# A change to a kernel

A Trainium2 kernel in Tile for eight cores. Each change is traced through the code before it is run; then its result is given, and at the end why.

## The inputs

From the reference program:

~~~python
kernel_name = 'mk_conv_preact_d2_conv_nchw32_4fd965'
def setup_float32(seed: int = 0):
    np.random.seed(seed)
    _w = jnp.asarray
    def _rec_inputs():
        import jax
        import jax.numpy as jnp
        _gk = jax.random.key(0)
        x = -0.00033 + 1 * jax.random.normal(jax.random.fold_in(_gk, 1), (8, 32, 252, 252), jnp.float32)
        return x
    x = _rec_inputs()
    def _L0_conv_setup():
        import jax, jax.numpy as jnp
        import numpy as np
        key = jax.random.key(0)
        k1, k2 = jax.random.split(key)
        x = jax.random.normal(k1, (8, 32, 252, 252), dtype=jnp.float32)
        weight = jax.random.normal(k2, (32, 32, 5, 5), dtype=jnp.float32)
        return {'x': x, 'weight': weight}
    _L0_conv_all = _L0_conv_setup()
    _L0_conv_in = {k: v for k, v in _L0_conv_all.items() if k in ('weight', )}
    del _L0_conv_all
    def _L1_conv_setup():
        import jax, jax.numpy as jnp
        import numpy as np
        key = jax.random.key(0)
        k1, k2 = jax.random.split(key)
        x = jax.random.normal(k1, (8, 32, 252, 252), dtype=jnp.float32)
        weight = jax.random.normal(k2, (32, 32, 5, 5), dtype=jnp.float32)
        return {'x': x, 'weight': weight}
    _L1_conv_all = _L1_conv_setup()
    _L1_conv_in = {k: v for k, v in _L1_conv_all.items() if k in ('weight', )}
    del _L1_conv_all
    return {
        "x": x,
        "L0_conv_weight": _L0_conv_in["weight"],
        "L1_conv_weight": _L1_conv_in["weight"],
    }
def setup_inputs():
    return {k: jnp.asarray(v).astype(jnp.bfloat16) for k, v in setup_float32(0).items()}
~~~

## The kernel

This version passes the check below.

~~~python
import numpy as np
import concourse.bass as bass
import concourse.tile as tile
from concourse import mybir
from concourse.libnrt import (
    PhysicalAddress,
    get_dma_mask_from_physical,
    logical_to_physical_core_id,
)
BF = mybir.dt.bfloat16
F32 = mybir.dt.float32
ALU = mybir.AluOpType
ACTF = mybir.ActivationFunctionType
GROUPS = [list(range(8))]
NIMG, C, H, W = 8, 32, 252, 252
EPS = 1e-5
TAPS = (0, 1, 2, 4, 3)
def input_shard_spec():
    return {}
def _tables():
    selm = np.zeros((8, 128, 2, 3, 16), np.float32)
    for k in range(8):
        for layer, off in ((0, -2), (1, -1)):
            for s in range(4):
                for c in range(32):
                    p = s * 32 + c
                    selm[k, p, layer, 0, c // 2] = 1.0
                    selm[k, p, layer, 1, c // 2] = -1.0 if 32 * k + off + s < 0 else 0.0
                    selm[k, p, layer, 2, c // 2] = 1.0 if 32 * k + off + 28 + s < H else 0.0
    sel2 = np.zeros((128, 16), np.float32)
    for p in range(128):
        sel2[p, (p % 32) // 2] = 1.0 / (2 * H * W)
    eq = np.zeros((2, 2, 128), np.float32)
    eq[0, 0] = 1.0
    eq[1, 1] = 1.0
    ident = np.tile(np.eye(32, dtype=np.float32), (1, 4))
    idm = np.zeros((128, 4, 128), np.float32)
    for o in range(32):
        for r in range(4):
            for s in range(4):
                a = 1.0 if s == r + 1 else 0.0
                b = 1.0 if (s == 0 and r == 3) else 0.0
                for m, v in enumerate((a, (a + b) / 2, (a - b) / 2, b)):
                    idm[s * 32 + o, m, r * 32 + o] = v
    core = np.zeros((8, 128, 2), np.int32)
    core[0, :, 0] = 1
    core[7, :, 1] = 1
    return selm, sel2, eq, ident, idm, core
def kernel(tc, ins, outs):
    nc = tc.nc
    x, w0, w1 = ins["x"], ins["L0_conv_weight"], ins["L1_conv_weight"]
    out = outs[0]
    Pool, SP = mybir.EngineType.Pool, mybir.EngineType.SP
    selm_np, sel2_np, eq_np, ident_np, idm_np, core_np = _tables()
    d_selm = nc.inline_tensor(selm_np.reshape(8, 128, 96))
    d_sel2 = nc.inline_tensor(sel2_np)
    d_eq = nc.inline_tensor(eq_np)
    d_ident = nc.inline_tensor(ident_np)
    d_idm = nc.inline_tensor(idm_np)
    d_core = nc.inline_tensor(core_np)
    from contextlib import ExitStack
    with ExitStack() as es:
        cst = es.enter_context(tc.sbuf_pool(name="cst", bufs=1))
        tp = es.enter_context(tc.sbuf_pool(name="tp", bufs=2))
        vp = es.enter_context(tc.sbuf_pool(name="vp", bufs=2))
        wp = es.enter_context(tc.sbuf_pool(name="wp", bufs=3))
        ep = es.enter_context(tc.sbuf_pool(name="ep", bufs=2))
        jp = es.enter_context(tc.sbuf_pool(name="jp", bufs=1))
        op = es.enter_context(tc.sbuf_pool(name="op", bufs=2))
        sp = es.enter_context(tc.sbuf_pool(name="sp", bufs=3))
        rb = es.enter_context(tc.sbuf_pool(name="rb", bufs=2))
        ps = es.enter_context(tc.psum_pool(name="ps", bufs=6))
        ps2 = es.enter_context(tc.psum_pool(name="ps2", bufs=2))
        dr = es.enter_context(tc.tile_pool(name="dr", bufs=3, space=bass.MemoryType.DRAM))
        es.enter_context(tc.manual_schedule())
        wraw = cst.tile([32, 2, 800], BF, name="wraw")
        ident_f = cst.tile([32, 128], F32, name="ident_f")
        idm_f = cst.tile([128, 4, 128], F32, name="idm_f")
        sel2 = cst.tile([128, 1, 16], F32, name="sel2")
        eq = cst.tile([2, 2, 128], F32, name="eq")
        selm = cst.tile([128, 2, 3, 16], F32, name="selm")
        corem = cst.tile([128, 2], mybir.dt.int32, name="corem")
        warm = cst.tile([128, 1], F32, name="warm")
        nc.vector.memset(warm[:], 1.0)
        nc.scalar.dma_start(out=ident_f[:], in_=d_ident[:, :])
        nc.scalar.dma_start(out=wraw[:, 0, :], in_=w0[:, :, :, :].rearrange("o i a b -> o (i a b)"))
        nc.scalar.activation(warm[:], warm[:], ACTF.Sqrt)
        xt = cst.tile([128, NIMG, 10, 256], BF, name="xt")
        regs = {}
        def on(eng):
            if eng.engine not in regs:
                pid = eng.partition_id()
                regs[eng.engine] = (pid, eng.snap(pid * 32), eng.snap(pid // 7), eng.snap((7 - pid) // 7))
            return regs[eng.engine]
        xf = x[:, :, :, :].rearrange("b c h w -> b c (h w)")
        def load_interior(b, s, eng):
            k32 = on(eng)[1]
            sh = 4 if s == 3 else 0
            src = xf[b, :, bass.ds((k32 + 2) * W + (sh - 1), 24 * W)].rearrange("c (j f) -> c j f", f=4 * W)
            o = s * W - sh
            eng.dma_start(out=xt[32 * s : 32 * s + 32, b, 1:7, :], in_=src[:, :, o : o + 256])
        core0 = {(0, 0): 2, (0, 1): 1}
        core7 = {(7, 2): 250, (7, 3): 249, (8, 0): 2, (8, 1): 1, (8, 2): 2, (8, 3): 3, (9, 0): 4, (9, 1): 5, (9, 2): 6, (9, 3): 7}
        def load_edge(b0, b1, j, s, eng):
            _, k32, e7, e0 = on(eng)
            base = 4 * j + s - 2
            full = (j, s) in ((0, 2), (7, 1))
            m, d = (252, 0) if full else (250, 1)
            row = k32 + (base - d + 2 * m)
            if (j, s) in core0:
                row = row + e0 * (core0[(j, s)] - base)
            if (j, s) in core7:
                row = row + e7 * (core7[(j, s)] - base - 224)
            row = row % m + d
            p = slice(32 * s, 32 * s + 32)
            if full:
                eng.dma_start(out=xt[p, b0:b1, j, 1:253], in_=x[b0:b1, :, bass.ds(row, 1), :].rearrange("b c o w -> c (b o) w"))
            else:
                eng.dma_start(out=xt[p, b0:b1, j, :], in_=xf[b0:b1, :, bass.ds(row * W - 1, 256)].rearrange("b c w -> c b w"))
        for s in range(4):
            load_interior(0, s, nc.scalar)
        for j in (0, 7):
            for s in range(4):
                load_edge(0, 2, j, s, nc.scalar if s == 3 else nc.sync)
        nc.gpsimd.dma_start(out=idm_f[:], in_=d_idm[:, :, :])
        nc.gpsimd.dma_start(out=sel2[:, 0, :], in_=d_sel2[:, :])
        nc.gpsimd.dma_start(out=eq[:], in_=d_eq[:, :, :])
        pid = on(nc.sync)[0]
        nc.sync.dma_start(out=selm[:].rearrange("p a b c -> p (a b c)"), in_=d_selm[bass.ds(pid, 1), :, :].rearrange("o p f -> (o p) f"))
        for j in (8, 9):
            for s in range(4):
                load_edge(0, 2, j, s, nc.sync)
        for s in range(4):
            load_interior(1, s, nc.scalar)
        nc.scalar.dma_start(out=wraw[:, 1, :], in_=w1[:, :, :, :].rearrange("o i a b -> o (i a b)"))
        nc.sync.dma_start(out=corem[:], in_=d_core[bass.ds(pid, 1), :, :].rearrange("o p f -> (o p) f"))
        for s in range(4):
            load_interior(2, s, nc.sync)
        for j in (0, 7, 8, 9):
            for s in range(4):
                load_edge(2, NIMG, j, s, nc.sync)
        for b in range(3, NIMG):
            for s in range(4):
                load_interior(b, s, nc.sync)
        ident = cst.tile([32, 128], BF, name="ident")
        nc.vector.tensor_copy(ident[:], ident_f[:])
        idm = cst.tile([128, 4, 128], BF, name="idm")
        nc.vector.tensor_copy(idm[:], idm_f[:])
        m16 = cst.tile([128, 2, 128], mybir.dt.int32, name="m16")
        nc.gpsimd.memset(m16[:], 0)
        for q in range(2):
            nc.vector.tensor_scalar(m16[:, q, :], m16[:, q, :], corem[:, q : q + 1], None, ALU.add)
        wb = cst.tile([128, 2, 4, 640], BF, name="wb")
        nc.gpsimd.memset(wb[:, :, 0, :], 0.0)
        nc.gpsimd.memset(wb[:, :, 3, :], 0.0)
        for l in range(2):
            wv = wraw[:, l, :].rearrange("o (i t) -> o i t", t=25)
            ta = ps.tile([128, 512], F32, name="strm")
            tb = ps.tile([128, 512], F32, name="strm")
            for t in range(25):
                src = wv[:, :, (t % 5) * 5 + TAPS[t // 5]]
                dst = ta[0:32, t * 32 : t * 32 + 32] if t < 15 else tb[0:32, (t - 15) * 32 : (t - 15) * 32 + 32]
                nc.tensor.matmul(dst, lhsT=src, rhs=ident[:, 0:32], start=True, stop=True)
            wt = cst.tile([32, 800], BF, name=f"wt{l}")
            nc.vector.tensor_copy(wt[:, 0:480], ta[0:32, 0:480])
            nc.scalar.copy(wt[:, 480:800], tb[0:32, 0:320])
            tc_ = ps.tile([128, 512], F32, name="strm")
            td = ps.tile([128, 512], F32, name="strm")
            nc.tensor.matmul(tc_[:, 0:480], lhsT=ident[:], rhs=wt[:, 0:480], start=True, stop=True)
            nc.tensor.matmul(td[:, 0:320], lhsT=ident[:], rhs=wt[:, 480:800], start=True, stop=True)
            wl = cst.tile([128, 5, 160], BF, name=f"wl{l}")
            nc.vector.tensor_copy(wl[:, 0:3, :], tc_[:, 0:480].rearrange("p (b f) -> p b f", b=3))
            nc.scalar.copy(wl[:, 3:5, :], td[:, 0:320].rearrange("p (b f) -> p b f", b=2))
            for s in range(4):
                p = slice(32 * s, 32 * s + 32)
                na = (s + 1) * 32
                nb = (4 - s) * 32
                wbA = wb[p, l, 0, :].rearrange("p (b f) -> p b f", b=5)
                wbB = wb[p, l, 3, :].rearrange("p (b f) -> p b f", b=5)
                nc.vector.tensor_copy(wbA[:, :, 0:na], wl[p, :, 160 - na : 160])
                nc.vector.tensor_copy(wbB[:, :, 128 - nb : 128], wl[p, :, 0:nb])
            nc.vector.tensor_tensor(wb[:, l, 1, :], wb[:, l, 0, :], wb[:, l, 3, :], ALU.add)
            nc.vector.tensor_tensor(wb[:, l, 2, :], wb[:, l, 0, :], wb[:, l, 3, :], ALU.subtract)
            nc.vector.tensor_scalar(wb[:, l, 1:3, :], wb[:, l, 1:3, :], 0.5, None, ALU.mult)
        def halo(eng, v):
            eng.tensor_copy(v[:, :, 0:1], v[:, :, 2:3])
            eng.tensor_copy(v[:, :, 253:254], v[:, :, 251:252])
            eng.tensor_copy(v[:, :, 254:255], v[:, :, 250:251])
            eng.tensor_copy(v[:, :, 255:256], v[:, :, 3:4])
        stt = cst.tile([128, 2, NIMG, 6, 2], F32, name="stt")
        nc.vector.memset(stt[:], 0.0)
        def square(v, j0, j1, acc):
            junk = jp.tile([128, 7, 252], BF, name="junk")
            nc.scalar.activation(junk[:, 0 : j1 - j0, :], v[:, j0:j1, 1:253], ACTF.Square, accum_out=acc)
        def total(v, j0, j1, acc, eng="act"):
            if eng == "act":
                junk = jp.tile([128, 7, 252], BF, name="junk")
                nc.scalar.activation(junk[:, 0 : j1 - j0, :], v[:, j0:j1, 1:253], ACTF.Copy, accum_out=acc)
            else:
                junk = jp.tile([128, 7, 252], BF, name="junk2")
                nc.vector.tensor_scalar(junk[:, 0 : j1 - j0, :], v[:, j0:j1, 1:253], 1.0, 0.0, ALU.mult, ALU.add, accum_out=acc)
        XREG = ((0, 0), (1, 1), (2, 2))
        YREG = ((0, 0), (1, 0), (2, 0), (3, 0), (4, 2), (5, 1))
        def xstats_part(b, n, eng="act"):
            j0, j1 = ((0, 7), (0, 1), (7, 8))[n]
            square(xt[:, b], j0, j1, stt[:, 0, b, n, 1:2])
            total(xt[:, b], j0, j1, stt[:, 0, b, n, 0:1], eng)
        def send(*which):
            pst = ps2.tile([128, 128], F32, name="pst")
            for q in range(2):
                l, b = which[min(q, len(which) - 1)]
                reg = YREG if l else XREG
                for n, (pair, region) in enumerate(reg):
                    nc.tensor.matmul(
                        pst[0:2, q * 16 : q * 16 + 16],
                        lhsT=stt[:, l, b, pair, :],
                        rhs=selm[:, l, region, :],
                        start=(n == 0),
                        stop=(n == len(reg) - 1),
                    )
            mine = sp.tile([2, 32], F32, name="mine")
            nc.scalar.copy(mine[:], pst[0:2, 0:32])
            every = sp.tile([2, 8, 32], F32, name="every")
            with tc.collective(replica_groups=GROUPS, shared_outs=[every[:]], sems=1, stream="stat") as cc:
                n = cc.remote_dma_broadcast_einops(every[:], mine[:], remote_sem=cc.sems[0], repeat="R p f -> S p R f")
                cc.wait_inc(cc.sems[0], n, acquire=[every[:]])
            return every
        def receive_a(every):
            tot = sp.tile([2, 32], F32, name="tot")
            nc.vector.tensor_reduce(tot[:], every[:].rearrange("q r f -> q f r"), mybir.AxisListType.X, ALU.add)
            return tot
        def receive_bc(tot):
            bc = ps2.tile([128, 128], F32, name="pst")
            for q in range(2):
                nc.tensor.matmul(bc[:, q * 32 : q * 32 + 32], lhsT=eq[:, q, :], rhs=tot[:], start=True, stop=True)
            return bc
        def receive_b(bc):
            tmp = sp.tile([128, 4, 16], F32, name="tmp")
            nc.vector.tensor_tensor(tmp[:], bc[:, 0:64].rearrange("p (a g) -> p a g", g=16), sel2[:].broadcast_to([128, 4, 16]), ALU.mult)
            mv = sp.tile([128, 4], F32, name="mv")
            nc.vector.tensor_reduce(mv[:], tmp[:], mybir.AxisListType.X, ALU.add)
            nsq = sp.tile([128, 2], F32, name="nsq")
            nc.vector.scalar_tensor_tensor(nsq[:], mv[:, 0:2], -1.0, mv[:, 0:2], ALU.mult, ALU.mult)
            nc.vector.tensor_tensor(nsq[:], nsq[:], mv[:, 2:4], ALU.add)
            nc.vector.tensor_scalar(nsq[:], nsq[:], 0.0, EPS, ALU.max, ALU.add)
            nc.scalar.activation(nsq[:], nsq[:], ACTF.Sqrt)
            hl = sp.tile([128, 2, 2], BF, name="hl")
            nc.vector.tensor_copy(hl[:, 0, :], mv[:, 0:2])
            nc.vector.tensor_tensor(hl[:, 1, :], mv[:, 0:2], hl[:, 0, :], ALU.subtract)
            return mv, nsq, hl
        def receive_c(mv, nsq, hl):
            rs = sp.tile([128, 2], F32, name="rs")
            nc.vector.reciprocal(rs[:], nsq[:])
            return [(mv[:, q : q + 1], rs[:, q : q + 1], hl[:, :, q]) for q in range(2)]
        def weights(l, gn):
            ws = wp.tile([128, 4, 640], BF, name="ws")
            nc.vector.tensor_scalar(ws[:, :, 512:640], wb[:, l, :, 512:640], gn[1], None, ALU.mult)
            nc.gpsimd.tensor_tensor(ws[:, :, 512:640], ws[:, :, 512:640], idm[:], ALU.add)
            nc.vector.tensor_scalar(ws[:, :, 0:512], wb[:, l, :, 0:512], gn[1], None, ALU.mult)
            return ws[:].rearrange("p m (b f) -> p m b f", b=5)
        def bias_of(wv, gn):
            bp = ps2.tile([128, 128], F32, name="pst")
            for b in range(5):
                nc.tensor.matmul(bp[:, 0:2], lhsT=wv[:, 1, b, :], rhs=gn[2], start=(b == 0), stop=(b == 4))
            bias = sp.tile([128, 2], F32, name="bias")
            nc.vector.tensor_reduce(bias[:, 1:2], bp[:, 0:2], mybir.AxisListType.X, ALU.add)
            nc.vector.scalar_tensor_tensor(bias[:, 0:1], bias[:, 1:2], -2.0, gn[0], ALU.mult, ALU.add)
            return bias[:, 0:1]
        def product(wv, t, m, t0, nt):
            strm = ps.tile([128, 512], F32, name="strm")
            for b in range(5):
                nc.tensor.matmul(
                    strm[:, 0 : nt * 252],
                    lhsT=wv[:, m, b, :],
                    rhs=t[:, m, t0 : t0 + nt, 4 - TAPS[b] : 256 - TAPS[b]],
                    start=(b == 0),
                    stop=(b == 4),
                )
            return strm[:, 0 : nt * 252].rearrange("p (t w) -> p t w", t=nt)
        def copy_out(s2, nt):
            c2 = ep.tile([128, 2, 252], F32, name="c2")
            nc.scalar.copy(c2[:, 0:nt], s2)
            return c2[:, 0:nt]
        def evac_mid(s1, c2, bias, nt, y1, acc):
            e = ep.tile([128, 2, 252], F32, name="e")
            nc.vector.scalar_tensor_tensor(e[:, 0:nt], c2, bias, s1, ALU.add, ALU.add)
            nc.vector.scalar_tensor_tensor(y1, s1, bias, c2, ALU.add, ALU.subtract, accum_out=acc)
            return e[:, 0:nt]
        def evac_end(st, e, y, acc):
            if acc is None:
                nc.vector.tensor_tensor(y, st, e, ALU.add)
            else:
                nc.vector.scalar_tensor_tensor(y, st, 1.0, e, ALU.mult, ALU.add, accum_out=acc)
        t0s, t1s, ys, w0s, w1s, gn0, gn1 = {}, {}, {}, {}, {}, {}, {}
        def t0_half(b, half, eng):
            v = xt[:, b]
            if half == 0:
                halo(eng, v)
                t0s[b] = tp.tile([128, 4, 3, 256], BF, name="t0")
            t = t0s[b]
            va = v[:, 0:9, :].rearrange("p (t i) w -> p i t w", i=3)
            v0, v1, v2 = va[:, 0], va[:, 1], va[:, 2]
            v3 = v[:, 1:10, :].rearrange("p (t i) w -> p i t w", i=3)[:, 2]
            if half == 0:
                eng.tensor_tensor(t[:, 2], v2, v1, ALU.subtract)
                eng.tensor_tensor(t[:, 1], v1, v2, ALU.add)
            else:
                eng.tensor_tensor(t[:, 0], v0, v2, ALU.subtract)
                eng.tensor_tensor(t[:, 3], v3, v1, ALU.subtract)
        def edges(b):
            y = ys[b]
            halo(nc.vector, y)
            yi = y[:].rearrange("p a b -> p (a b)").bitcast(mybir.dt.int32).rearrange("p (a b) -> p a b", a=9)
            nc.vector.copy_predicated(yi[0:32, 0], m16[64:96, 0, :], yi[64:96, 0])
            nc.vector.copy_predicated(yi[32:64, 7], m16[96:128, 1, :], yi[96:128, 6])
            nc.vector.copy_predicated(yi[64:96, 7], m16[64:96, 1, :], yi[64:96, 6])
            nc.vector.copy_predicated(yi[96:128, 7], m16[32:64, 1, :], yi[32:64, 8])
        def t1_all(b):
            v = ys[b]
            t = tp.tile([128, 4, 3, 256], BF, name="t1")
            t1s[b] = t
            va = v[:, 0:6, :].rearrange("p (t i) w -> p i t w", i=3)
            v0, v1, v2 = va[:, 0], va[:, 1], va[:, 2]
            v3 = v[:, 1:7, :].rearrange("p (t i) w -> p i t w", i=3)[:, 2]
            nc.vector.tensor_tensor(t[:, 2, 0:2], v2, v1, ALU.subtract)
            nc.vector.tensor_tensor(t[:, 1, 0:2], v1, v2, ALU.add)
            nc.vector.tensor_tensor(t[:, 0, 0:2], v0, v2, ALU.subtract)
            nc.vector.tensor_tensor(t[:, 3, 0:2], v3, v1, ALU.subtract)
            nc.vector.tensor_tensor(t[:, 1, 2], v[:, 7], v[:, 7], ALU.add)
            nc.vector.tensor_tensor(t[:, 0, 2], v[:, 6], v[:, 7], ALU.subtract)
            nc.vector.tensor_tensor(t[:, 3, 2], v[:, 8], v[:, 7], ALU.subtract)
        def gather(img, o):
            st = dr.tile([128, 2016], BF, name="st")
            sv = st[:].rearrange("(c q) f -> c (q f)", q=4).rearrange("c (g r w) -> r c g w", r=4, w=252)
            recv = rb.tile([128, 7, 2016], BF, name="recv")
            rq = [recv[32 * q : 32 * q + 32] for q in range(4)]
            sq = st[:].rearrange("(c q) f -> q c f", q=4)
            with tc.collective(replica_groups=GROUPS, shared_outs=[recv[:]], sems=4, stream="rows", alternate_barrier_sems=True) as cc:
                for arm in tc.SwitchCoreId([Pool, SP], n=128):
                    me = arm.logical % 8
                    base = arm.logical - me
                    def ph(r):
                        return logical_to_physical_core_id(base + r, 0, trn_type="TRN2")
                    if me != 0:
                        for g0, g1 in ((0, 6), (6, 8)):
                            for r in range(4):
                                nc.sync.dma_start(out=sv[r][:, g0:g1], in_=o[r * 32 : r * 32 + 32, g0:g1])
                        t = PhysicalAddress.from_phys(ph(0))
                        mask = get_dma_mask_from_physical(arm.pa.phys, ph(0))
                        for q in range(4):
                            cc.remote_dma(rq[q][:, me - 1], sq[q], remote_sem=cc.sems[q], pid=t.pnc, routing_id=t.rid, dma_engine_mask=mask)
                    else:
                        for r in range(4):
                            nc.sync.dma_start(out=out[img, :, 0:32, :].rearrange("c (g r) w -> r c g w", r=4)[r], in_=o[r * 32 : r * 32 + 32])
                        cc.wait_entry_barrier(synchronizes=[recv[:]])
                        tot = sum(bin(get_dma_mask_from_physical(ph(s), ph(0))).count("1") for s in range(1, 8))
                        mid = out[img, :, 32:224, :].rearrange("c (k q h) w -> q c k (h w)", q=4, h=8)
                        last = out[img, :, 224:252, :].rearrange("c h w -> c (h w)")
                        for q in range(4):
                            cc.wait_inc(cc.sems[q], tot, acquire=[rq[q]])
                            n = 2016 if q < 3 else 1008
                            nc.sync.dma_start(out=mid[q], in_=rq[q][:, 0:6])
                            nc.sync.dma_start(out=last[:, 2016 * q : 2016 * q + n], in_=rq[q][:, 6, 0:n])
        def phase_a(a, hooks):
            def hook(name):
                for f in hooks.get(name, ()):
                    f()
            wv, gn, t = w0s[a], gn0[a], t0s[a]
            y = vp.tile([128, 9, 256], BF, name="y")
            ys[a] = y
            yv = y[:].rearrange("p (t i) w -> p i t w", i=3)
            bias = None
            hook("start")
            for ch, (t0, nt) in enumerate(((0, 2), (2, 1))):
                dst = lambda i: yv[:, i, t0 : t0 + nt, 1:253]
                acc = lambda n: stt[:, 1, a, n, 0:1]
                s2 = product(wv, t, 2, t0, nt)
                c2 = copy_out(s2, nt)
                if bias is None:
                    bias = bias_of(wv, gn)
                s1 = product(wv, t, 1, t0, nt)
                e = evac_mid(s1, c2, bias, nt, dst(1), acc((1, 4)[ch]))
                hook(f"m1_{ch}")
                s0 = product(wv, t, 0, t0, nt)
                evac_end(s0, e, dst(0), acc((0, 3)[ch]))
                hook(f"m0_{ch}")
                s3 = product(wv, t, 3, t0, nt)
                evac_end(s3, e, dst(2), acc(2) if ch == 0 else None)
                hook(f"m3_{ch}")
            square(y, 0, 6, stt[:, 1, a, 0, 1:2])
            square(y, 0, 1, stt[:, 1, a, 5, 1:2])
            total(y, 0, 1, stt[:, 1, a, 5, 0:1])
            square(y, 6, 7, stt[:, 1, a, 1, 1:2])
            square(y, 7, 8, stt[:, 1, a, 4, 1:2])
            edges(a)
            hook("end")
        def phase_b(b, hooks):
            def hook(name):
                for f in hooks.get(name, ()):
                    f()
            wv, gn, t = w1s[b], gn1[b], t1s[b]
            o = op.tile([128, 8, 252], BF, name="o")
            ov = o[:, 0:6, :].rearrange("p (t i) w -> p i t w", i=3)
            s2 = product(wv, t, 2, 0, 2)
            c2 = copy_out(s2, 2)
            bias = bias_of(wv, gn)
            s1 = product(wv, t, 1, 0, 2)
            e = evac_mid(s1, c2, bias, 2, ov[:, 1], None)
            hook("m1")
            s0 = product(wv, t, 0, 0, 2)
            evac_end(s0, e, ov[:, 0], None)
            hook("m0")
            s3 = product(wv, t, 3, 0, 2)
            evac_end(s3, e, ov[:, 2], None)
            hook("m3")
            s1 = product(wv, t, 1, 2, 1)
            c1 = ep.tile([128, 2, 252], F32, name="c2")
            nc.scalar.activation(c1[:, 0:1], s1, ACTF.Identity, bias=bias)
            s0 = product(wv, t, 0, 2, 1)
            evac_end(s0, c1[:, 0:1], o[:, 6:7], None)
            s3 = product(wv, t, 3, 2, 1)
            evac_end(s3, c1[:, 0:1], o[:, 7:8], None)
            gather(b, o)
        box = {}
        def do_send(b):
            box[b] = send((1, b), *([(0, b + 2)] if b + 2 < NIMG else []))
        def do_recv_a(b):
            box[b] = receive_a(box[b])
        def do_recv_bc(b):
            box[b] = receive_bc(box[b])
        def do_recv_b(b):
            box[b] = receive_b(box[b])
        def do_recv_c(b):
            got = receive_c(*box[b])
            gn1[b] = got[0]
            w1s[b] = weights(1, gn1[b])
            if b + 2 < NIMG:
                gn0[b + 2] = got[1]
        def do_w0(b):
            if b < NIMG:
                w0s[b] = weights(0, gn0[b])
        def do_t0(b, half):
            if b < NIMG:
                t0_half(b, half, nc.gpsimd)
        def do_xstats(b, parts):
            if b < NIMG:
                for n in parts:
                    xstats_part(b, n)
        for n in range(3):
            xstats_part(0, n, "dve")
        ev0 = send((0, 0))
        t0_half(0, 0, nc.vector)
        t0_half(0, 1, nc.vector)
        for n in range(3):
            xstats_part(1, n, "dve")
        bc0 = receive_bc(receive_a(ev0))
        rb0 = receive_b(bc0)
        (gn0[0], _) = receive_c(*rb0)
        do_w0(0)
        ev1 = send((0, 1))
        t0_half(1, 0, nc.vector)
        t0_half(1, 1, nc.vector)
        def first_recv():
            (gn0[1], _) = receive_c(*receive_b(receive_bc(receive_a(ev1))))
            do_w0(1)
        phase_a(0, {"m3_0": [first_recv, lambda: do_xstats(2, (0, 1, 2))], "end": [lambda: t1_all(0), lambda: do_t0(2, 0), lambda: do_t0(2, 1)]})
        phase_a(
            1,
            {
                "m1_0": [lambda: do_send(0)],
                "m1_1": [lambda: do_recv_a(0), lambda: do_recv_bc(0), lambda: do_recv_b(0)],
                "m0_1": [lambda: do_recv_c(0)],
                "end": [lambda: do_xstats(3, (0, 1, 2))],
            },
        )
        for b in range(NIMG):
            a = b + 1
            if b > 0 and a < NIMG:
                phase_a(
                    a,
                    {
                        "start": [lambda: do_recv_a(b)],
                        "m1_0": [lambda: do_recv_bc(b), lambda: do_recv_b(b)],
                        "m0_0": [lambda: do_recv_c(b), lambda: do_t0(a + 1, 0)],
                    },
                )
            elif b > 0:
                do_recv_a(b)
                do_recv_bc(b)
                do_recv_b(b)
                do_recv_c(b)
            hooks = {}
            if a < NIMG:
                hooks = {
                    "m1": [lambda: do_send(a)] if a > 0 else [],
                    "m0": [lambda: do_w0(b + 2), lambda: do_t0(a + 1, 1) if b > 0 else None, lambda: do_xstats(a + 3, (0, 1)) if b > 0 else None],
                    "m3": [lambda: t1_all(a), lambda: do_xstats(a + 3, (2,)) if b > 0 else None],
                }
            if b == 0:
                hooks["m0"] = [lambda: do_w0(2), lambda: do_xstats(4, (0, 1, 2))]
            phase_b(b, hooks)
~~~

## The check

Each version is built for the chip and then run in the instruction-level simulator with its race detector on. The run must end, and the outputs must be finite and agree with the reference within bounds. A version can fail by a data race, a semaphore race, a deadlock, NaN or inf, wrong values, a read of memory that it has not written, or a refusal by the build. The simulator fills memory that was never written with NaN and refuses most reads of bytes that still belong to an earlier tile. Tile gives a tile its slot at its first write; tiles of one tag take their slots in the order in which the code first writes them, while other ready work may be reordered; a deadlock over slots is found when the kernel is built.

## Change 1, to the kernel above

~~~diff
--- before.py
+++ after.py
@@ -1,3 +1,4 @@
+import ml_dtypes
 import numpy as np
 import concourse.bass as bass
 import concourse.tile as tile
@@ -55,14 +56,14 @@
     d_selm = nc.inline_tensor(selm_np.reshape(8, 128, 96))
     d_sel2 = nc.inline_tensor(sel2_np)
     d_eq = nc.inline_tensor(eq_np)
-    d_ident = nc.inline_tensor(ident_np)
-    d_idm = nc.inline_tensor(idm_np)
+    d_ident = nc.inline_tensor(ident_np.astype(ml_dtypes.bfloat16))
+    d_idm = nc.inline_tensor(idm_np.astype(ml_dtypes.bfloat16))
     d_core = nc.inline_tensor(core_np)
     from contextlib import ExitStack
     with ExitStack() as es:
         cst = es.enter_context(tc.sbuf_pool(name="cst", bufs=1))
         tp = es.enter_context(tc.sbuf_pool(name="tp", bufs=2))
-        vp = es.enter_context(tc.sbuf_pool(name="vp", bufs=2))
+        vp = es.enter_context(tc.sbuf_pool(name="vp", bufs=3))
         wp = es.enter_context(tc.sbuf_pool(name="wp", bufs=3))
         ep = es.enter_context(tc.sbuf_pool(name="ep", bufs=2))
         jp = es.enter_context(tc.sbuf_pool(name="jp", bufs=1))
@@ -74,15 +75,15 @@
         dr = es.enter_context(tc.tile_pool(name="dr", bufs=3, space=bass.MemoryType.DRAM))
         es.enter_context(tc.manual_schedule())
         wraw = cst.tile([32, 2, 800], BF, name="wraw")
-        ident_f = cst.tile([32, 128], F32, name="ident_f")
-        idm_f = cst.tile([128, 4, 128], F32, name="idm_f")
+        ident = cst.tile([32, 128], BF, name="ident")
+        idm = cst.tile([128, 4, 128], BF, name="idm")
         sel2 = cst.tile([128, 1, 16], F32, name="sel2")
         eq = cst.tile([2, 2, 128], F32, name="eq")
         selm = cst.tile([128, 2, 3, 16], F32, name="selm")
         corem = cst.tile([128, 2], mybir.dt.int32, name="corem")
         warm = cst.tile([128, 1], F32, name="warm")
         nc.vector.memset(warm[:], 1.0)
-        nc.scalar.dma_start(out=ident_f[:], in_=d_ident[:, :])
+        nc.scalar.dma_start(out=ident[:], in_=d_ident[:, :])
         nc.scalar.dma_start(out=wraw[:, 0, :], in_=w0[:, :, :, :].rearrange("o i a b -> o (i a b)"))
         nc.scalar.activation(warm[:], warm[:], ACTF.Sqrt)
         xt = cst.tile([128, NIMG, 10, 256], BF, name="xt")
@@ -117,43 +118,44 @@
                 eng.dma_start(out=xt[p, b0:b1, j, 1:253], in_=x[b0:b1, :, bass.ds(row, 1), :].rearrange("b c o w -> c (b o) w"))
             else:
                 eng.dma_start(out=xt[p, b0:b1, j, :], in_=xf[b0:b1, :, bass.ds(row * W - 1, 256)].rearrange("b c w -> c b w"))
-        for s in range(4):
-            load_interior(0, s, nc.scalar)
-        for j in (0, 7):
-            for s in range(4):
-                load_edge(0, 2, j, s, nc.scalar if s == 3 else nc.sync)
-        nc.gpsimd.dma_start(out=idm_f[:], in_=d_idm[:, :, :])
+        nc.gpsimd.dma_start(out=wraw[:, 1, :], in_=w1[:, :, :, :].rearrange("o i a b -> o (i a b)"))
+        nc.gpsimd.dma_start(out=idm[:], in_=d_idm[:, :, :])
         nc.gpsimd.dma_start(out=sel2[:, 0, :], in_=d_sel2[:, :])
         nc.gpsimd.dma_start(out=eq[:], in_=d_eq[:, :, :])
+        for s in range(4):
+            load_interior(0, s, nc.sync)
+        for j, s in ((0, 2), (0, 3), (7, 0), (7, 1), (7, 2), (7, 3)):
+            load_edge(0, 3, j, s, nc.scalar)
+        for j, s in ((0, 0), (0, 1)):
+            load_edge(0, 3, j, s, nc.sync)
         pid = on(nc.sync)[0]
         nc.sync.dma_start(out=selm[:].rearrange("p a b c -> p (a b c)"), in_=d_selm[bass.ds(pid, 1), :, :].rearrange("o p f -> (o p) f"))
+        for s in range(4):
+            load_interior(1, s, nc.sync)
         for j in (8, 9):
             for s in range(4):
-                load_edge(0, 2, j, s, nc.sync)
+                load_edge(0, 3, j, s, nc.sync)
         for s in range(4):
-            load_interior(1, s, nc.scalar)
-        nc.scalar.dma_start(out=wraw[:, 1, :], in_=w1[:, :, :, :].rearrange("o i a b -> o (i a b)"))
+            load_interior(2, s, nc.sync)
         nc.sync.dma_start(out=corem[:], in_=d_core[bass.ds(pid, 1), :, :].rearrange("o p f -> (o p) f"))
         for s in range(4):
-            load_interior(2, s, nc.sync)
+            load_interior(3, s, nc.sync)
         for j in (0, 7, 8, 9):
             for s in range(4):
-                load_edge(2, NIMG, j, s, nc.sync)
-        for b in range(3, NIMG):
+                load_edge(3, NIMG, j, s, nc.sync)
+        for b in range(4, NIMG):
             for s in range(4):
                 load_interior(b, s, nc.sync)
-        ident = cst.tile([32, 128], BF, name="ident")
-        nc.vector.tensor_copy(ident[:], ident_f[:])
-        idm = cst.tile([128, 4, 128], BF, name="idm")
-        nc.vector.tensor_copy(idm[:], idm_f[:])
-        m16 = cst.tile([128, 2, 128], mybir.dt.int32, name="m16")
-        nc.gpsimd.memset(m16[:], 0)
-        for q in range(2):
-            nc.vector.tensor_scalar(m16[:, q, :], m16[:, q, :], corem[:, q : q + 1], None, ALU.add)
         wb = cst.tile([128, 2, 4, 640], BF, name="wb")
         nc.gpsimd.memset(wb[:, :, 0, :], 0.0)
         nc.gpsimd.memset(wb[:, :, 3, :], 0.0)
-        for l in range(2):
+        wl = cst.tile([128, 2, 5, 160], BF, name="wl")
+        def copy_on(eng, dst, src):
+            if eng is nc.scalar:
+                eng.copy(dst, src)
+            else:
+                eng.tensor_copy(dst, src)
+        def spread_weights(l, ea, eb):
             wv = wraw[:, l, :].rearrange("o (i t) -> o i t", t=25)
             ta = ps.tile([128, 512], F32, name="strm")
             tb = ps.tile([128, 512], F32, name="strm")
@@ -162,26 +164,31 @@
                 dst = ta[0:32, t * 32 : t * 32 + 32] if t < 15 else tb[0:32, (t - 15) * 32 : (t - 15) * 32 + 32]
                 nc.tensor.matmul(dst, lhsT=src, rhs=ident[:, 0:32], start=True, stop=True)
             wt = cst.tile([32, 800], BF, name=f"wt{l}")
-            nc.vector.tensor_copy(wt[:, 0:480], ta[0:32, 0:480])
-            nc.scalar.copy(wt[:, 480:800], tb[0:32, 0:320])
+            copy_on(ea, wt[:, 0:480], ta[0:32, 0:480])
+            copy_on(eb, wt[:, 480:800], tb[0:32, 0:320])
             tc_ = ps.tile([128, 512], F32, name="strm")
             td = ps.tile([128, 512], F32, name="strm")
             nc.tensor.matmul(tc_[:, 0:480], lhsT=ident[:], rhs=wt[:, 0:480], start=True, stop=True)
             nc.tensor.matmul(td[:, 0:320], lhsT=ident[:], rhs=wt[:, 480:800], start=True, stop=True)
-            wl = cst.tile([128, 5, 160], BF, name=f"wl{l}")
-            nc.vector.tensor_copy(wl[:, 0:3, :], tc_[:, 0:480].rearrange("p (b f) -> p b f", b=3))
-            nc.scalar.copy(wl[:, 3:5, :], td[:, 0:320].rearrange("p (b f) -> p b f", b=2))
+            copy_on(ea, wl[:, l, 0:3, :], tc_[:, 0:480].rearrange("p (b f) -> p b f", b=3))
+            copy_on(eb, wl[:, l, 3:5, :], td[:, 0:320].rearrange("p (b f) -> p b f", b=2))
+        def place_weights(l, ea, eb):
             for s in range(4):
                 p = slice(32 * s, 32 * s + 32)
                 na = (s + 1) * 32
                 nb = (4 - s) * 32
                 wbA = wb[p, l, 0, :].rearrange("p (b f) -> p b f", b=5)
                 wbB = wb[p, l, 3, :].rearrange("p (b f) -> p b f", b=5)
-                nc.vector.tensor_copy(wbA[:, :, 0:na], wl[p, :, 160 - na : 160])
-                nc.vector.tensor_copy(wbB[:, :, 128 - nb : 128], wl[p, :, 0:nb])
-            nc.vector.tensor_tensor(wb[:, l, 1, :], wb[:, l, 0, :], wb[:, l, 3, :], ALU.add)
-            nc.vector.tensor_tensor(wb[:, l, 2, :], wb[:, l, 0, :], wb[:, l, 3, :], ALU.subtract)
-            nc.vector.tensor_scalar(wb[:, l, 1:3, :], wb[:, l, 1:3, :], 0.5, None, ALU.mult)
+                copy_on(ea, wbA[:, :, 0:na], wl[p, l, :, 160 - na : 160])
+                copy_on(eb, wbB[:, :, 128 - nb : 128], wl[p, l, :, 0:nb])
+            ea.tensor_tensor(wb[:, l, 1, :], wb[:, l, 0, :], wb[:, l, 3, :], ALU.add)
+            ea.tensor_tensor(wb[:, l, 2, :], wb[:, l, 0, :], wb[:, l, 3, :], ALU.subtract)
+            ea.tensor_scalar(wb[:, l, 1:3, :], wb[:, l, 1:3, :], 0.5, None, ALU.mult)
+        m16 = cst.tile([128, 2, 128], mybir.dt.int32, name="m16")
+        nc.gpsimd.memset(m16[:], 0)
+        def core_masks():
+            for q in range(2):
+                nc.vector.tensor_scalar(m16[:, q, :], m16[:, q, :], corem[:, q : q + 1], None, ALU.add)
         def halo(eng, v):
             eng.tensor_copy(v[:, :, 0:1], v[:, :, 2:3])
             eng.tensor_copy(v[:, :, 253:254], v[:, :, 251:252])
@@ -401,6 +408,7 @@
             wv, gn, t = w1s[b], gn1[b], t1s[b]
             o = op.tile([128, 8, 252], BF, name="o")
             ov = o[:, 0:6, :].rearrange("p (t i) w -> p i t w", i=3)
+            hook("start")
             s2 = product(wv, t, 2, 0, 2)
             c2 = copy_out(s2, 2)
             bias = bias_of(wv, gn)
@@ -422,80 +430,133 @@
             evac_end(s3, c1[:, 0:1], o[:, 7:8], None)
             gather(b, o)
         box = {}
+        def xsq(b):
+            for n, (j0, j1) in enumerate(((0, 7), (0, 1), (7, 8))):
+                square(xt[:, b], j0, j1, stt[:, 0, b, n, 1:2])
+        def xsum(b, eng="dve"):
+            for n, (j0, j1) in enumerate(((0, 7), (0, 1), (7, 8))):
+                total(xt[:, b], j0, j1, stt[:, 0, b, n, 0:1], eng)
+        def xstats(b, parts=(0, 1, 2)):
+            if b < NIMG:
+                for n in parts:
+                    xstats_part(b, n)
         def do_send(b):
-            box[b] = send((1, b), *([(0, b + 2)] if b + 2 < NIMG else []))
-        def do_recv_a(b):
+            box[b] = send((1, b), *([(0, b + 2)] if 1 <= b < NIMG - 2 else []))
+        def recv_tot(b):
             box[b] = receive_a(box[b])
-        def do_recv_bc(b):
+        def recv_bc(b):
             box[b] = receive_bc(box[b])
-        def do_recv_b(b):
+        def recv_stats(b):
             box[b] = receive_b(box[b])
-        def do_recv_c(b):
+        def recv_w(b):
             got = receive_c(*box[b])
             gn1[b] = got[0]
             w1s[b] = weights(1, gn1[b])
-            if b + 2 < NIMG:
+            if 1 <= b < NIMG - 2:
                 gn0[b + 2] = got[1]
         def do_w0(b):
             if b < NIMG:
                 w0s[b] = weights(0, gn0[b])
-        def do_t0(b, half):
+        def do_t0(b, half, eng=None):
             if b < NIMG:
-                t0_half(b, half, nc.gpsimd)
-        def do_xstats(b, parts):
-            if b < NIMG:
-                for n in parts:
-                    xstats_part(b, n)
-        for n in range(3):
-            xstats_part(0, n, "dve")
+                t0_half(b, half, eng or nc.gpsimd)
+        spread_weights(0, nc.vector, nc.scalar)
+        place_weights(0, nc.vector, nc.gpsimd)
+        xsq(0)
+        xsum(0)
         ev0 = send((0, 0))
-        t0_half(0, 0, nc.vector)
-        t0_half(0, 1, nc.vector)
-        for n in range(3):
-            xstats_part(1, n, "dve")
+        spread_weights(1, nc.scalar, nc.scalar)
+        xsq(1)
+        do_t0(0, 0, nc.vector)
+        do_t0(0, 1, nc.vector)
+        xsum(1)
+        xsum(2)
         bc0 = receive_bc(receive_a(ev0))
         rb0 = receive_b(bc0)
+        xsq(2)
         (gn0[0], _) = receive_c(*rb0)
         do_w0(0)
-        ev1 = send((0, 1))
-        t0_half(1, 0, nc.vector)
-        t0_half(1, 1, nc.vector)
-        def first_recv():
-            (gn0[1], _) = receive_c(*receive_b(receive_bc(receive_a(ev1))))
+        ev1 = send((0, 1), (0, 2))
+        do_t0(1, 0, nc.vector)
+        do_t0(1, 1, nc.vector)
+        core_masks()
+        place_weights(1, nc.gpsimd, nc.gpsimd)
+        first = {}
+        def first_stats():
+            first["bc"] = receive_b(first["bc"])
+        def first_tot():
+            first["bc"] = receive_a(ev1)
+        def first_bc():
+            first["bc"] = receive_bc(first["bc"])
+        def first_w():
+            gn0[1], gn0[2] = receive_c(*first["bc"])
             do_w0(1)
-        phase_a(0, {"m3_0": [first_recv, lambda: do_xstats(2, (0, 1, 2))], "end": [lambda: t1_all(0), lambda: do_t0(2, 0), lambda: do_t0(2, 1)]})
+        phase_a(
+            0,
+            {
+                "m1_0": [first_tot],
+                "m3_0": [first_bc, first_stats],
+                "m1_1": [first_w],
+                "m3_1": [lambda: do_t0(2, 0), lambda: do_t0(2, 1)],
+                "end": [lambda: t1_all(0)],
+            },
+        )
         phase_a(
             1,
             {
-                "m1_0": [lambda: do_send(0)],
-                "m1_1": [lambda: do_recv_a(0), lambda: do_recv_bc(0), lambda: do_recv_b(0)],
-                "m0_1": [lambda: do_recv_c(0)],
-                "end": [lambda: do_xstats(3, (0, 1, 2))],
+                "m0_0": [lambda: do_send(0)],
+                "m3_0": [lambda: do_w0(2), lambda: xsum(3)],
+                "end": [lambda: xsq(3), lambda: t1_all(1), lambda: do_t0(3, 0), lambda: do_t0(3, 1)],
             },
         )
-        for b in range(NIMG):
+        phase_a(
+            2,
+            {
+                "start": [lambda: recv_tot(0)],
+                "m1_0": [lambda: recv_bc(0), lambda: recv_stats(0)],
+                "m0_0": [lambda: do_send(1), lambda: recv_w(0)],
+                "m3_0": [lambda: xsum(4)],
+                "end": [lambda: t1_all(2), lambda: xsq(4)],
+            },
+        )
+        phase_b(
+            0,
+            {
+                "start": [lambda: recv_tot(1)],
+                "m1": [lambda: recv_bc(1), lambda: recv_stats(1)],
+                "m0": [lambda: do_send(2), lambda: recv_w(1), lambda: do_w0(3)],
+            },
+        )
+        phase_b(
+            1,
+            {
+                "start": [lambda: recv_tot(2)],
+                "m1": [lambda: recv_bc(2), lambda: recv_stats(2)],
+                "m0": [lambda: recv_w(2), lambda: do_w0(4), lambda: do_t0(4, 0)],
+                "m3": [lambda: xstats(5), lambda: do_t0(4, 1)],
+            },
+        )
+        for b in range(2, NIMG):
             a = b + 1
-            if b > 0 and a < NIMG:
-                phase_a(
-                    a,
-                    {
-                        "start": [lambda: do_recv_a(b)],
-                        "m1_0": [lambda: do_recv_bc(b), lambda: do_recv_b(b)],
-                        "m0_0": [lambda: do_recv_c(b), lambda: do_t0(a + 1, 0)],
-                    },
-                )
-            elif b > 0:
-                do_recv_a(b)
-                do_recv_bc(b)
-                do_recv_b(b)
-                do_recv_c(b)
+            if a < NIMG:
+                hooks = {}
+                if b > 2:
+                    hooks = {
+                        "start": [lambda: recv_tot(b)],
+                        "m1_0": [lambda: recv_bc(b), lambda: recv_stats(b)],
+                        "m0_0": [lambda: recv_w(b), lambda: do_t0(a + 1, 0)],
+                    }
+                phase_a(a, hooks)
+            else:
+                recv_tot(b)
+                recv_bc(b)
+                recv_stats(b)
+                recv_w(b)
             hooks = {}
             if a < NIMG:
                 hooks = {
-                    "m1": [lambda: do_send(a)] if a > 0 else [],
-                    "m0": [lambda: do_w0(b + 2), lambda: do_t0(a + 1, 1) if b > 0 else None, lambda: do_xstats(a + 3, (0, 1)) if b > 0 else None],
-                    "m3": [lambda: t1_all(a), lambda: do_xstats(a + 3, (2,)) if b > 0 else None],
+                    "m1": [lambda: do_send(a)],
+                    "m0": [lambda: do_w0(b + 2) if b > 2 else None, lambda: do_t0(a + 1, 1) if b > 2 else None, lambda: xstats(a + 3, (0, 1))],
+                    "m3": [lambda: t1_all(a), lambda: xstats(a + 3, (2,))],
                 }
-            if b == 0:
-                hooks["m0"] = [lambda: do_w0(2), lambda: do_xstats(4, (0, 1, 2))]
             phase_b(b, hooks)
~~~

### Trace

1. The diff, hunk by hunk.
   - `ident` and `idm` become bf16 inline constants loaded directly; the f32 tiles and two casts go.
   - Pool `vp` goes from 2 to 3 slots. `tp` stays at 2, `wp` at 3, `ps` at 6, `ps2` at 2, `sp` at 3.
   - Loads are reordered: edges cover images 0–2, then 3–7; `w1` moves to the Pool queue.
   - Weight preparation splits into `spread_weights` and `place_weights` with chosen engines; `wl` becomes one tile.
   - `core_masks` is deferred.
   - `phase_b` gains a `hook("start")`.
   - Prologue: `phase_a(0)`, `(1)`, `(2)`, then `phase_b(0)`, `(1)`, then a loop from b=2. Sends pair differently.

2. Constants. `d_ident` and `d_idm` hold 0, 1, 0.5 and -0.5, all exact in bf16. Source and destination dtypes agree, so the scalar and Pool DMAs do not cast. The first readers, the `spread_weights` matmuls and the `weights` add, use the names the DMAs write.

3. Loads. Are all bytes of `xt` written? Interiors 0 to 3 are explicit and `range(4, NIMG)` covers 4–7. Edges: j=0 has s=2,3 on scalar and s=0,1 on sync; j=7 has all four on scalar; j=8,9 are on sync. Images 3–7 get every j and s. Full rows leave columns 0 and 253–255 unwritten, but `halo` writes those before the T reads, and statistics read only `1:253`. Covered.

4. Engines in weight preparation. `spread_weights(0, nc.vector, nc.scalar)` and `spread_weights(1, nc.scalar, nc.scalar)` read PSUM on VectorE and ScalarE only. `place_weights` gives GpSimd only `wl` and `wb`, both SBUF, so the Trainium skill's PSUM rule for GpSimd is met. Each slice `p` is read and written on the same partitions. The zero memsets of `wb` precede the copies, and sums come after. `m16` is filled before the first `edges`.

5. Statistics. Does each send read finished sums? `send((0,1),(0,2))` follows `xsq(1)`, `xsum(1)`, `xsum(2)`, `xsq(2)`. `do_send(1)` carries image 3: `xsum(3)` is at `m3_0` of `phase_a(1)`, `xsq(3)` at its end. `do_send(2)` carries image 4, done by the end of `phase_a(2)`. `do_send(3)` carries 5, from `phase_b(1)`. `do_send(5)` carries 7, from `phase_b(3)`. `do_send(0)` carries no x image, and `recv_w(0)` does not set `gn0[2]`; `first_w` does. Values line up.

6. Slots of `sp`. `mv` order: e0, e1, r0, r1, r2. The fourth, r1 in `phase_b(0)`, takes e0, last used in `phase_a(0)`. The fifth, r2 in `phase_b(1)`, takes e1, last used by the bias of `phase_a(2)`. Those uses lie earlier. `every` is consumed in turn.

7. Slots of `ws` (3). Order: w0(0), w0(1), w0(2), w1(0), w1(1), w0(3), w1(2), w0(4). The eighth is at `m0` of `phase_b(1)`. Live then: w1(1), w0(3), w1(2). Can it get a slot? It must wait until w1(1) is released by the remaining products of `phase_b(1)`: s3, s1, s0, s3. Those take four `strm` slots of six, earlier ones being drained, and no later VectorE work is needed to issue them. PE can finish alone, so per-engine order survives; VectorE merely stalls.

8. Slots of `t0` (2). t0(2) is at `m3_1` of `phase_a(0)`, after its last product; t0(3) follows `phase_a(1)`; t0(4) is in `phase_b(1)`, after `phase_a(2)`; t0(5) is in `phase_a(4)`, after `phase_a(3)`. Each takes a slot whose readers are earlier.

9. Slots of `t1` (2). `t1_all(0)` is at the end of `phase_a(0)`, `t1_all(1)` at the end of `phase_a(1)`, `t1_all(2)` at the end of `phase_a(2)`. t1(0)'s readers are the products of `phase_b(0)`, t1(1)'s those of `phase_b(1)`; both phases come after `phase_a(2)` in the code. So the first write of t1(2), `nc.vector.tensor_tensor(t[:, 2, 0:2], v2, v1, ALU.subtract)`, needs a third slot while two tiles are live. The old code wrote t1(1) at `m3` of `phase_b(0)` and t1(2) at `m3` of `phase_b(1)`: never more than two live.

10. Can `phase_b(0)` finish with VectorE standing at that write? PE issues s2 and the bias matmuls, then s1. Hook `m1` issues `recv_bc(1)`, a PE matmul with `rhs=tot[:]`. `tot` is written by `receive_a`, a VectorE reduce at hook `start` of `phase_b(0)`, behind `t1_all(2)` in VectorE order. s0, s3 and the second chunk stand behind that matmul on PE. t1(0) is released only after the last of them. The ring is: t1(2) write → release of t1(0) → last product of `phase_b(0)` → `recv_bc(1)` → `tot` on VectorE → t1(2) write.

11. Does anything break the ring? If VectorE's stream were reordered around the blocked write, `receive_a`, `evac_mid` and the rest of `phase_b(0)` could go first, since none needs t1(2). But the kernel enters `tc.manual_schedule()` and interleaves engine streams by hand through hooks, which points to program order being kept on each engine. `vp` going to 3 adds a `y` slot, not a `t1` slot. Its exact behaviour is not printed, so an escape remains possible.

12. Remaining places. From b=3 the loop keeps two `t1` tiles and three `ws` tiles. `gather` is unchanged, and all cores issue the collectives in one order.

13. Weighing. Data, operands, statistics and other tags close. The open place is the third live `t1` tile in two slots, with a PE–VectorE ring in written order. The forecast is a slot deadlock, found when the kernel is built, with a pass possible only if the scheduler moves later VectorE work past the blocked write.

Verdict before the run: it deadlocks (chance of passing: 30 in 100).

### Result

The version deadlocked.

~~~text
concourse.bass_interp.DeadlockException: Deadlock detected!
Tile t1_843 (needed by I-844, InstTensorTensor from kernel.py::332) is waiting for a slot of tag 't1' (without tag= or offset=, a tile's tag is its name) of pool 'tp' (bufs=2); all of that tag's slots are held by t1_556, t1_690.
If the tiles on a line above must be live at the same time, raise bufs= for their tag or give some of them another tag.
Core 0, ins I-845, InstTensorTensor from kernel.py::333 deadlocked waiting for instruction I-844, InstTensorTensor from kernel.py::332 to start in instruction I-845
Core 0, ins I-846, InstTensorTensor from kernel.py::334 deadlocked waiting for instruction I-845, InstTensorTensor from kernel.py::333 to start in instruction I-846
Core 0, ins I-847, InstTensorTensor from kernel.py::335 deadlocked waiting for instruction I-846, InstTensorTensor from kernel.py::334 to start in instruction I-847
Core 0, ins I-848, InstTensorTensor from kernel.py::336 deadlocked waiting for instruction I-847, InstTensorTensor from kernel.py::335 to start in instruction I-848
Core 0, ins I-849, InstTensorTensor from kernel.py::337 deadlocked waiting for instruction I-848, InstTensorTensor from kernel.py::336 to start in instruction I-849
Core 0, ins I-850, InstTensorTensor from kernel.py::338 deadlocked waiting for instruction I-849, InstTensorTensor from kernel.py::337 to start in instruction I-850
Core 0, ins I-859, InstTensorReduce from kernel.py::237 deadlocked waiting for instruction I-850, InstTensorTensor from kernel.py::338 to start in instruction I-859
Core 0, ins I-875, InstTensorReduce from kernel.py::273 deadlocked waiting for instruction I-859, InstTensorReduce from kernel.py::237 to start in instruction I-875
Core 0, ins I-876, InstTensorScalarPtr from kernel.py::274 deadlocked waiting for instruction I-875, InstTensorReduce from kernel.py::273 to complete in instruction I-876
Core 0, ins I-884, InstTensorScalarPtr from kernel.py::293 
~~~

## Trying a fix

Steps 9 and 10 found this. In the message, t1_556 and t1_690, the tiles of images 0 and 1, hold both slots of tag 't1' of pool 'tp'; t1_843, image 2's, waits at I-844, with reduce I-859 behind it. Moving `t1_all(2)` to `m3` of `phase_b(1)` restores the old order without a third slot.

~~~diff
--- before.py
+++ after.py
@@ -517,5 +517,5 @@
                 "m0_0": [lambda: do_send(1), lambda: recv_w(0)],
                 "m3_0": [lambda: xsum(4)],
-                "end": [lambda: t1_all(2), lambda: xsq(4)],
+                "end": [lambda: xsq(4)],
             },
         )
@@ -534,5 +534,5 @@
                 "m1": [lambda: recv_bc(2), lambda: recv_stats(2)],
                 "m0": [lambda: recv_w(2), lambda: do_w0(4), lambda: do_t0(4, 0)],
-                "m3": [lambda: xstats(5), lambda: do_t0(4, 1)],
+                "m3": [lambda: t1_all(2), lambda: xstats(5), lambda: do_t0(4, 1)],
             },
         )
~~~

By `m3` of `phase_b(1)` every reader of t1(0) is earlier in the code, and t1(2) is ready before `phase_b(2)`. `y` of image 2 stays live longer, but `vp` has three slots and y(3) takes y(0)'s. SBUF use does not grow. The wait of the eighth `ws` tile for w1(1) needs only four `strm` tiles of six. A later fault hidden by this one is the main risk. Chance of passing: 80 in 100.

The patched version passed the check.

The run confirms that the written order now gives every `t1` tile a slot, and that nothing hidden behind the first fault fails the check; it was not run on a chip. The patch cures the fault. It gives up building image 2's tile ahead of `phase_b(0)`; the tiles of images 0 and 1 are still built early. The `"start"` hook of `phase_b(1)` is another place by code order, untested.

## Why change 1 failed

The rule is the Tile contract, which the message repeats: a tag has bufs slots, and when all of them are held a new tile waits for the release of an old one. Where an engine keeps its written order, as under `tc.manual_schedule()` here, a wait is harmless only if the remaining readers of an old tile can finish without work queued behind it. Before the change, `t1_all(a)` at `m3` of `phase_b(b)` gave the tile of image b+1 the slot of image b-1, whose readers all stood earlier in the code.

On a chip. The build stops while the instructions are being ordered, so no program exists and nothing reaches a chip.

The trace in hindsight. The forecast was right, and steps 9 and 10 decided it. One count in step 12 is too high, without effect on the forecast: from b=3 at most two `ws` tiles are live by code order, not three, since `do_w0(b + 2)` writes the next layer-0 tile only in `phase_b(b)`, after `phase_a(a)` has finished with the one before it.

Step 11 left an escape by reordering, because the behaviour of `tc.manual_schedule()` is not printed. The result settles that doubt for these instructions: I-859 waits for I-850 to start, so VectorE kept the written order. The patched version keeps the wait of the eighth `ws` tile from step 7 and passes, so that wait closes no ring in the check.

To carry over. When a reordering writes tiles of one tag ahead of their readers, count the tiles live at each first write against bufs. If one is over, check whether the readers that would free a slot depend on work queued behind the blocked write on its own engine.
